# A change to a kernel

A Trainium2 kernel in raw Bass. Each change is traced through the code before it is run; then its result is given, and at the end why.

## The inputs

From the reference program:

~~~python
kernel_name = 'mk_lm_tower_d1_tok_ids1024_r4_c0cdb6'
~~~

The reference program's inputs, by name, type and shape:

~~~text
x: int32 [4, 1024]
L0_tok_coeff_weight: float32 [50257, 4]
L0_tok_base_embed_weight: float32 [4, 256]
L0_tok_lang_bias: float32 [4, 256]
L0_attn_Wv: float32 [256, 256]
L0_attn_bv: float32 [256]
L0_attn_Wo: float32 [256, 256]
L0_attn_bo: float32 [256]
L0_ffn_moe_router: float32 [256, 8]
L0_ffn_moe_w13: float32 [8, 256, 1024]
L0_ffn_moe_w2: float32 [8, 512, 256]
~~~

## The kernel

This version passes the check below. Parts that the changes do not touch are left out, as marked.

~~~python
import math
from contextlib import ExitStack
import concourse.bass as bass
from concourse import mybir
F32 = mybir.dt.float32
BF16 = mybir.dt.bfloat16
F16 = mybir.dt.float16
I32 = mybir.dt.int32
U32 = mybir.dt.uint32
ALU = mybir.AluOpType
ACT = mybir.ActivationFunctionType
X = mybir.AxisListType.X
ds = bass.ds
P = 128
NBATCH, S, D = 4, 1024, 256
T = NBATCH * S
NT = T // P
KT = S // P
H = 16
DK = D // H
NB = 4
NA = NB + 1
E, FF = 8, 512
PART = 32
NSPLIT = 6
HG = H // 4
XR0 = 64
XC0 = XR0 + NA
XROWS = XC0 + NB
QROWS = XROWS + NA * NA
ONE_PAIR = 0x3F803F80
NJ = D // DK
# ... lines 33 to 36 left out
LEAD = 16
# ... lines 38 to 40 left out
XW = D + 2
DE = D + E
SLOTS = T // P
TROWS = 3 * P
# ... lines 45 to 58 stand in the diff
class Parts:
    pass
class Carve:
    def __init__(self, room):
        self.room, self.at = room, 0
    def __call__(self, name, shape, dt=F32):
        size = 2 if dt in (BF16, F16) else 4
        n = math.prod(shape[1:])
        words = -(-n * size // 4)
        view = self.room[0:shape[0], self.at:self.at + words]
        self.at += -(-words // 8) * 8
        assert self.at <= self.room.shape[1], (name, self.at, self.room.shape)
        if dt != F32:
            view = view.bitcast(dt)
        if n * size % 4:
            view = view[:, 0:n]
        if len(shape) > 2:
            names = "abcdef"[0:len(shape) - 1]
            view = view.rearrange(f"p ({' '.join(names)}) -> p {' '.join(names)}", **dict(zip(names[1:], shape[2:])))
        return view
class Chain:
    def __init__(self, eng, sem):
        self.eng, self.sem, self.n = eng, sem, 0
    def __call__(self, instruction):
        self.n += 1
        instruction.then_inc(self.sem, 1)
# ... lines 85 to 91 stand in the diff
    m5T, bv_s = early("m5T", [P, 2, NA]), early("bv_s", [P, 2])
    rep, kmov, m5_rows = early("rep", [P, 2, PART]), early("kmov", [P, 2, H, PART]), early("m5_rows", [P, 2, PART])
    k1, k2, kres = early("k1", [PART, H * PART], BF16), early("k2", [PART, H * PART], BF16), early("kres", [PART, H * PART])
# ... lines 95 to 103 left out
    z_c, xa = xtok[:, :, XC0:XROWS], xtok[:, :, XR0:XC0]
    pool_step = sem("a_pool_step")
    x_in, small_in, wv_in, later_in = sem("x_in"), sem("small_in"), sem("wv_in"), sem("later_in")
    const_ready, gathered = sem("const_ready"), [sem(f"gathered{b}") for b in range(NBATCH)]
    kr_ready, kq_in, kr_copied, kr_saved = sem("kr_ready"), sem("kq_in"), sem("kr_copied"), sem("kr_saved")
    dve_out, pe_step, va_zeroed, xq_set = sem("w_dve_out"), sem("w_pe_step"), sem("va_zeroed"), sem("xq_set")
    submax, exped, xtok_ready, va_ready = sem("submax"), sem("exped"), sem("xtok_ready"), sem("va_ready")
    ak_ready, xT_mm, xT_copied = sem("ak_ready"), sem("xT_mm"), sem("xT_copied")
    ak_mm, ak_copied, xq_copied = sem("ak_mm"), sem("ak_copied"), sem("xq_copied")
    own_mm, own_read, krb_ready = sem("own_mm"), sem("own_read"), sem("krb_ready")
    consts_ready, heads_in = sem("consts_ready"), sem("heads_in")
# ... lines 115 to 124 left out
    h1s, xn, rows = tmp("h1s", [P, 2, 2, DE]), tmp("xn", [P, 2, D]), tmp("rows", [P, 2, 2, XW], I32)
    rows_h, rows_f = rows[:].bitcast(F16), rows[:].bitcast(F32)
    top, top_i, top_f = tmp("top", [P, 2, 8]), tmp("top_i", [P, 2, 8], U32), tmp("top_f", [P, 2, 2])
    picked, chosen = tmp("picked", [P, 4, E]), tmp("chosen", [P, 2, E], BF16)
# ... lines 129 to 134 stand in the diff
    WB = 3
    count_i, tiles = tmp("count_i", [P, E], I32), tmp("tiles", [P, E])
    first = [tmp(f"first{i}", [P, E]) for i in range(4)]
# ... lines 138 to 141 left out
    slot_i, second_i = tmp("slot_i", [P, LCOLS], I32), tmp("second_i", [P, LCOLS], I32)
    te_f = qf[0:1].rearrange("p g q -> p (g q)").bitcast(F32)[:, 0:(E - 1) * LCOLS].rearrange("p (e t) -> p e t", e=E - 1)
    te_sum = tmp("te_sum", [1, LCOLS])
# ... lines 145 to 153 stand in the diff
    w_raw = tmp("w_raw", [P, WB, 2 * FF])
# ... lines 155 to 157 left out
    scores_ready, exp_done, summed = sem("scores_ready"), sem("exp_done"), sem("a_summed")
# ... lines 159 to 162 left out
    h_mm, h_copied, chosen_ready = sem("h_mm"), sem("h_copied"), sem("chosen_ready")
    rank_mm, rank_read, pos_ready = sem("rank_mm"), sem("rank_read"), sem("pos_ready")
# ... lines 165 to 167 left out
    w_in, w_hi, w_lo = [sem(f"w_in{k}") for k in range(WB)], sem("w_hi"), sem("w_lo")
    wo_in, blank_in, ex_in = sem("wo_in"), sem("blank_in"), sem("ex_in")
    router_mm, router_copied = sem("router_mm"), sem("router_copied")
    blk_ready, pair_mm, pair_copied = sem("blk_ready"), sem("pair_mm"), sem("pair_copied")
    near_ready, near_mm = sem("near_ready"), sem("near_mm")
    row_ready, table_in, table_copied, table_turned = sem("row_ready"), sem("table_in"), sem("table_copied"), sem("table_turned")
# ... lines 174 to 179 stand in the diff
    ROWB, NEARB = (0, 3), 3
    LAST = GROUPS - 1
    BC, BCT, PROD, M5T, KMOV, MMASK = range(1, 7)
    ZT, TRI, TOT = 256, 288, 288 + 2 * E
    pieces = []
    for e in range(E):
        for c in range(2):
            pieces.append((w13[e, P * c:P * c + P, :], g.w13_p[:, 0, c, e, :], g.w13_p[:, 1, c, e, :]))
# ... lines 188 to 199 stand in the diff
        return item // GITEMS, item % GITEMS // 8, item % 8 // 4, item % 4
# ... lines 201 to 206 stand in the diff
        out_rows = out[0:T].rearrange("(t p) d -> p t d", p=P)
        x_rows = g.xrows.rearrange("(t p) d -> p t d", p=P)
        def load(n):
            if n >= WB:
                sp.wait_ge(w_lo, n - WB + 1)
            sp.dma_start(raw(n), pieces[n][0]).then_inc(w_in[n % WB], 16)
        def store_h(grp):
            t = tile_of(grp, 0)
            sp.wait_ge(h_copied, 2 * grp + 2)
            sp.dma_start(out_rows[:, t:t + 2], h1s[:, grp % 2, :, 0:D]).then_inc(h_stored[grp % 2], 16)
        def store_x(grp):
            t = tile_of(grp, 0)
            sp.wait_ge(rows_ready, grp + 1)
            sp.dma_start(x_rows[:, t:t + 2], rows[:, grp % 2]).then_inc(x_stored[grp % 2], 16)
        def weights_and_keys():
# ... lines 222 to 231 left out
            sp.dma_start(g.woT_s[:, :, 0:D], ins["woT"].rearrange("(c p) e -> p c e", p=P)).then_inc(later_in, 16)
            sp.dma_start(wo_s, ins["wo"].rearrange("(c p) d -> p c d", p=P)).then_inc(wo_in, 16)
# ... lines 234 to 240 left out
            sp.dma_start(g.resid[XC0:XROWS, :], g.bt_ext[:]).then_inc(ex_in, 16)
        def heads_of_batches():
# ... lines 243 to 268 stand in the diff
                    sp.wait_ge(consts_ready, 1)
                for n in range(TROWS // P):
                    sp.dma_start(g.table[P * n:P * n + P, :], g.blank[:]).then_inc(blank_in, 16)
            if grp >= 1:
# ... lines 273 to 290 stand in the diff
                store_x(LAST)
            tiles_of.turn_x(sp, j % XBUF, j // XBUF + 1)
        if initial:
            sp.wait_ge(heads_in, 16 * (NBATCH - 1))
            sp.wait_ge(kr_saved, 16)
        for k in range(2):
            sp.wait_ge(h_stored[k], 16 * (GROUPS // 2))
            sp.wait_ge(x_stored[k], 16 * (GROUPS // 2))
    def tensor(pe):
        def query_product(grp, half):
# ... lines 301 to 303 left out
            if initial and half == 0 and grp == 1:
                pe.wait_ge(pair_copied, KT // 2)
# ... lines 306 to 310 left out
            pe.matmul(PS[:, UB, :], g.krb[:, b % 2, P * hg:P * hg + P],
                      g.xq[:, S * b + 512 * half:S * b + 512 * half + 512], start=True, stop=True).then_inc(u_mm, 1)
        def scores(u):
            if u >= BUFS:
                pe.wait_ge(exp_done, u - BUFS + 1)
            for i, item in enumerate(unit_items(u)):
                grp, kt, c, slot = place_of(item)
                if item % GITEMS in (0, 4):
                    pe.wait_ge(qf_ready, 2 * grp + 1 + c)
                if initial and item % (HG * GITEMS) == 0:
                    pe.wait_ge(ak_copied, grp // HG + 1)
# ... lines 322 to 325 left out
        def sums(quad):
            grp, kt, c, _ = place_of(4 * quad)
            if quad % GQUADS == 0 and grp >= 1:
                pe.wait_ge(acc_copied, grp)
            if initial and quad % (HG * GQUADS) == 0:
# ... lines 331 to 337 stand in the diff
        def fold(grp):
            pe.wait_ge(acc_copied, grp + 1)
# ... lines 340 to 345 stand in the diff
            batch = preparing(grp, 1)
            if batch is not None:
                pe.wait_ge(xT_copied, 2 * batch + 2)
# ... lines 349 to 361 left out
        def tile_rows(grp, kk):
# ... lines 363 to 371 left out
            else:
                pe.wait_ge(h_copied, 2 * grp + 1)
            pe.matmul(PS[:, UB, 0:DE], g.xT[0:XROWS, P * t:P * t + P], g.resid[:], start=True, stop=False)
            pe.matmul(PS[:, UB, 0:DE], z_blk[:, grp % 2, kk, :], g.pair[:, t % KT, :], start=False, stop=True).then_inc(h_mm, 1)
# ... lines 376 to 379 left out
        def last_rows():
            pe.wait_ge(z_placed, LAST + 1)
            for kk in range(2):
                t = tile_of(LAST, kk)
                pe.matmul(PS[:, ROWB[kk], 0:DE], z_blk[:, LAST % 2, kk, :], g.pair[:, t % KT, :], start=False, stop=True).then_inc(h_mm, 1)
        def slot_table():
# ... lines 386 to 388 left out
            pe.wait_ge(table_copied, 1)
# ... lines 390 to 403 stand in the diff
            tiles_of.wait_rows(pe, j + XBUF)
            tiles_of.down(pe, j % XBUF, j, now)
            tiles_of.up(pe, j % XBUF, j + XBUF, coming)
        def rank(grp):
            pe.wait_ge(chosen_ready, grp + 1)
            pe.wait_ge(u_read, min(2 * grp + 6, 2 * GROUPS))
            batch = preparing(grp + 1, 1)
            if batch is not None:
                pe.wait_ge(xT_copied, 2 * batch + 1)
# ... lines 413 to 505 left out
        def after(quad):
            grp, at = quad // GQUADS, quad % GQUADS
# ... lines 508 to 539 left out
            if at == ready and initial and grp == GROUPS - HG:
                pe.wait_ge(u_read, 2 * grp + 4)
# ... lines 542 to 548 stand in the diff
                turn_tokens(preparing(grp, 1), 1, UB)
            if at == 15 and preparing(grp, 2):
                pe.wait_ge(rank_read, grp)
# ... lines 552 to 556 left out
        if initial:
# ... lines 558 to 561 left out
            pe.wait_ge(kq_in, 16 * NA)
# ... lines 563 to 569 left out
        for u in range(UNITS):
# ... lines 571 to 575 left out
            while 4 * quad + 3 < WIDE * u and 4 * quad + 3 < ITEMS:
# ... lines 577 to 580 left out
                    after(quad)
# ... lines 582 to 589 stand in the diff
        while quad < ITEMS // 4:
# ... lines 591 to 593 left out
        tiles_of.wait_rows(pe, 1)
# ... lines 595 to 597 left out
        tiles_of.wait_rows(pe, 2)
        lead_up(2)
        turn(LAST)
        tiles_of.wait_rows(pe, 3)
# ... lines 602 to 614 left out
    def gpsimd(pool):
        def low(n):
            pool.wait_ge(w_hi, n + 1)
            pool.tensor_tensor(pieces[n][2], raw(n), pieces[n][1], ALU.subtract).then_inc(w_lo, 1)
# ... lines 619 to 626 left out
        def lead_rows():
            for k in range(2):
                pool.wait_ge(noted[k], 64 * ((CUT + 2 - k) // 2))
            pool.wait_ge(lead_row_ready, 1)
# ... lines 631 to 636 stand in the diff
                pool.wait_ge(h_stored[k], 16 * ((CUT + 2 - k) // 2))
                pool.wait_ge(x_stored[k], 16 * ((CUT + 2 - k) // 2))
            for j in range(XBUF):
                tiles_of.gather(pool, j)
        def gather(batch):
            for t in range(KT * batch, KT * batch + KT):
                pool.indirect_dma_start(g.cw[:, t, :], None, ins["coeff"],
# ... lines 644 to 652 stand in the diff
            step(pool.memset(g.xT[0:XR0, 0:S], 0.0))
            step(pool.memset(own_head, 1.0))
            step(pool.affine_select(own_head, own_head, [[1, S]], ALU.is_ge, 0.0, 0, -NR))
            pool.affine_select(own_head, own_head, [[-1, S]], ALU.is_ge, 0.0, NR - 1, NR).then_inc(heads_ready, 1)
# ... lines 657 to 670 left out
            pool.sem_inc(consts_ready, 1)
# ... lines 672 to 688 left out
        for grp in range(GROUPS):
            if preparing(grp, 2) is not None:
# ... lines 691 to 711 stand in the diff
            pool.wait_ge(noted[k], 64 * ((GROUPS - k) // 2))
# ... lines 713 to 718 left out
        for k in range(2):
            pool.wait_ge(h_stored[k], 16 * (GROUPS // 2))
            pool.wait_ge(x_stored[k], 16 * (GROUPS // 2))
    def scalar(act):
        token_units = {(GITEMS * HG * (batch - 1) + 4 * 12) // WIDE: batch for batch in range(1, NBATCH)} if initial else {}
        gap_units = {(GITEMS * (grp + 2) + 4 * 9) // WIDE: grp for grp in range(GROUPS - 2)}
# ... lines 725 to 733 stand in the diff
        def first_tokens():
# ... lines 735 to 737 left out
            for half in range(2):
                act.wait_ge(xT_mm, half + 1)
                act.copy(g.xT[XR0:QROWS, 512 * half:512 * half + 512], PS[XR0:QROWS, half, :]).then_inc(xT_copied, 1)
# ... lines 741 to 744 left out
            act.copy(g.ak[:, 0:S], PS[:, 2, :].bitcast(BF16)).then_inc(ak_copied, 1)
        def last_rows():
# ... lines 747 to 751 left out
            act.copy(rows_h[:, LAST % 2, :, 0:D], xn[:]).then_inc(halved, 1)
        if initial:
            first_tokens()
        for u in range(UNITS):
            act.wait_ge(scores_ready, u + 1)
            if u >= RING:
                act.wait_ge(summed, (WIDE * (u - RING) + WIDE - 1) // 4 + 1)
            n, buf, at = len(unit_items(u)), WIDE * (u % BUFS), WIDE * (u % RING)
# ... lines 760 to 764 left out
                exponents(token_units[u])
# ... lines 766 to 778 stand in the diff
                gap_exp(LAST)
            tiles_of.copy_y(act, j % XBUF, j)
            tiles_of.silu(act, j % XBUF, j + XBUF)
    def vector(dve):
        link = Chain(dve, dve_step)
        def query_features(grp, half):
# ... lines 785 to 792 left out
            if half == 0 and grp >= 2:
                dve.wait_ge(scores_ready, (GITEMS * (grp - 1) - 1) // WIDE + 1)
# ... lines 795 to 816 left out
        def copy_rows(grp, kk):
            dve.wait_ge(h_mm, 2 * grp + kk + 1)
            if kk == 0 and grp >= 2:
                dve.wait_ge(h_stored[grp % 2], 16 * (grp // 2))
            dve.tensor_copy(h1s[:, grp % 2, kk, :], PS[:, ROWB[kk] if grp == LAST else UB, 0:DE]).then_inc(h_copied, 1)
        def choose(grp):
            logit = h1s[:, grp % 2, :, D:DE]
            dve.wait_ge(h_copied, 2 * grp + 2)
# ... lines 825 to 834 left out
        def normalise(grp):
            h = h1s[:, grp % 2, :, 0:D]
# ... lines 837 to 848 stand in the diff
                link(dve.scalar_tensor_tensor(t1[:], y[:], scale, y[:], ALU.mult, ALU.mult))
                link(dve.tensor_tensor(t1[:], t1[:], var[:], ALU.mult))
                link(dve.scalar_tensor_tensor(y[:], t1[:], -3.0, y[:], ALU.add, ALU.mult))
# ... lines 852 to 858 stand in the diff
            h = h1s[:, grp % 2, :, 0:D]
# ... lines 860 to 869 left out
        def last_slots():
# ... lines 871 to 876 left out
            for k in range(4):
                dve.tensor_scalar(row_hot[:, k, :], g.iota_r[:], at_row[:, k:k + 1], None, ALU.is_equal)
                hot = dve.tensor_scalar(tile_hot[:, k, :], g.iota_r[:, 0:LCOLS], at_tile[:, k:k + 1],
# ... lines 880 to 891 stand in the diff
            link(dve.tensor_copy(count_i[:], lead_gap[:]))
            link(dve.tensor_scalar(count_i[:], count_i[:], 7, None, ALU.logical_shift_right))
            link(dve.tensor_copy(full[:], count_i[:]))
            src = full
            for i, step in enumerate((1, 2, 4)):
                dve.tensor_copy(lead_at[i][:, 0:step], src[:, 0:step])
                link(dve.tensor_tensor(lead_at[i][:, step:], src[:, step:], src[:, 0:E - step], ALU.add))
                src = lead_at[i]
            link(dve.tensor_tensor(lead_at[3][:], src[:], full[:], ALU.subtract))
            dve.tensor_scalar(lead_at[0][:, 0:E - 1], lead_at[3][:, 1:E], g.row_no[:], None, ALU.is_le)
            dve.tensor_scalar(taken[:], lead_at[3][:], -1.0, float(LEAD), ALU.mult, ALU.add)
            link(dve.tensor_scalar(lead_gap[:, 0:E - 1], full[:, 0:E - 1], -1.0, float(SLOTS), ALU.mult, ALU.add))
# ... lines 904 to 909 stand in the diff
            link(dve.tensor_tensor(lead_te[:], g.iota_r[0:1, 0:LEAD].unsqueeze(1).to_broadcast([1, E - 1, LEAD]),
# ... lines 911 to 917 stand in the diff
        def lead_slots():
            dve.wait_ge(lead_turned, 1)
            link(dve.tensor_tensor(lead_slot[:], PS[:, UB, 0:LEAD], g.spare_row[:, 0:LEAD], ALU.min))
            dve.tensor_scalar(g.idx_tok[:, 0:LEAD], lead_slot[:], 1, None, ALU.logical_shift_right).then_inc(lead_ready, 1)
            dve.tensor_scalar(lead_second[:], lead_slot[:], 1, None, ALU.bitwise_and).then_inc(lead_ready, 1)
            dve.wait_ge(lead_ready, 2)
            dve.tensor_copy(g.second[:, 0:LEAD], lead_second[:]).then_inc(lead_ready, 1)
# ... lines 925 to 1155 left out
        def router_out():
# ... lines 1157 to 1165 left out
            dve.tensor_copy(g.resid[0:H, :], PS[0:H, UB, 64:64 + DE]).then_inc(router_copied, 1)
# ... lines 1167 to 1182 left out
        if initial:
            dve.scalar_tensor_tensor(g.krb[0:PART, 1, :], k2[:], g.part_c[0:PART, 1:2], kres[:], ALU.mult, ALU.add)
# ... lines 1185 to 1190 stand in the diff
                own_top(preparing(grp - 1, 2), UB)
            if grp == (1 if initial else 0):
# ... lines 1193 to 1203 left out
            if grp >= 1:
# ... lines 1205 to 1216 stand in the diff
                tokens_normal(preparing(grp, 1))
# ... lines 1218 to 1231 left out
            if initial and grp == 0:
# ... lines 1233 to 1242 stand in the diff
            if preparing(grp, 0):
# ... lines 1244 to 1248 left out
            if initial and grp == GROUPS - HG:
# ... lines 1250 to 1257 stand in the diff
        lead_hidden(1)
        place_blocks(LAST)
# ... lines 1260 to 1286 left out
def row_maxima(g, sem, tmp):
    PS = g.PS
    xTr, xtile = tmp("xTr", [P, T]), tmp("xtile", [XROWS, 2, P])
    part, rest = tmp("rm_part", [H, 2, 512], BF16), tmp("rm_rest", [H, 2, 512])
    u_s, rmax = tmp("u_s", [P, HG, 4, P]), tmp("rmax", [P, NT, H])
    kr = tmp("rm_kr", [XC0, H * PART])
    kr_back, back = sem("rm_kr_back"), sem("rm_back")
    zeroed, replicated, u_mm, u_copied = sem("rm_zeroed"), sem("rm_replicated"), sem("rm_u_mm"), sem("rm_u_copied")
# ... lines 1295 to 1304 stand in the diff
        sp.dma_start(kr[XR0:XC0, :], g.kr_rows).then_inc(kr_back, 16)
        sp.wait_ge(replicated, 64)
        sp.wait_ge(kr_back, 16)
    def vector(dve):
        dve.sem_inc(u_copied, FREE)
        dve.sem_inc(maxed, FREE)
# ... lines 1311 to 1316 stand in the diff
                dve.wait_ge(u_mm, t + FREE)
                dve.tensor_copy(xtile[XR0:XC0, 0, :], g.xT[XR0:XC0, ds(t * P, P)]).then_inc(tile_in, 1)
                dve.wait_ge(u_mm, t + 1 + FREE)
                dve.wait_ge(scored, t * H + FREE)
# ... lines 1321 to 1324 left out
                for h in range(H):
                    dve.wait_ge(scored, t * H + h + 1 + FREE)
                    m = 2 + 2 * (h % 2)
                    dve.tensor_reduce(rmax[:, ds(t, 1), h], PS[:, m:m + 2, :].rearrange("p b k -> p (b k)").unsqueeze(1), X, ALU.max).then_inc(maxed, 1)
        dve.wait_ge(maxed, NT * H + FREE)
        dve.tensor_scalar(rmax[:], rmax[:], -1.0, None, ALU.mult).then_inc(negated, 1)
        link = Chain(dve, taken)
# ... lines 1332 to 1334 left out
        for n in range(8):
            dve.wait_ge(turned, n + 1)
            shift = PS[0:H, n, :]
            spread = g.xq[:, S * (n // 2):S * (n // 2) + S].rearrange("p (j r) -> p r j", j=NJ)[:, 32 * (n % 2):32 * (n % 2) + 32, :]
# ... lines 1339 to 1345 left out
    def tensor(pe):
# ... lines 1347 to 1350 left out
        with pe.Fori(0, NBATCH) as b:
            with pe.Fori(0, KT) as q:
                t = b * KT + q
                pe.wait_ge(tile_in, t + 1)
                pe.wait_ge(u_copied, t + FREE)
# ... lines 1356 to 1359 left out
                pe.wait_ge(u_copied, t + 1 + FREE)
                for h in range(H):
                    m = 2 + 2 * (h % 2)
                    pe.wait_ge(maxed, t * H + max(h - 1, 0) + FREE)
# ... lines 1364 to 1371 left out
            last.then_inc(turned, 1)
# ... lines 1373 to 1386 stand in the diff
    up_mm, sp_step = sem("up_mm"), sem("sp_step")
    silu_done, hid_ready, split_step, hid_split = sem("silu_done"), sem("hid_ready"), sem("split_step"), sem("hid_split")
# ... lines 1389 to 1398 left out
    def turn_x(sp, k, round_):
        sp.wait_ge(xs_in[k], 16 * round_ + 16)
        sp.sem_inc(sp_step, 1)
        sp.dma_start_transpose(xsT[:, k], xs[:, k, 0:4 * P]).then_inc(xT_in[k], 16)
    def turn_hidden(sp, k, j):
        sp.wait_ge(hid_split, j + 1)
        sp.sem_inc(sp_step, 1)
# ... lines 1406 to 1426 left out
    def lead_gather(pool, j):
        if j == XBUF:
            pool.sem_inc(y_free, XBUF + 1)
        next_gather(pool, j, 1)
# ... lines 1431 to 1533 left out
    def scalar(act):
        def body(i, last):
            for k in range(XBUF):
# ... lines 1537 to 1540 left out
                elif k == 0:
                    act.wait_ge(hid_turned, 1)
                    act.copy(hidT[XBUF - 1][:, 0:4, :], PS[:, HTB, :].rearrange("p (c r) -> p c r", c=4)).then_inc(hi_ready, 1)
        steps(act, body)
    def vector(dve):
        def body(i, last):
            for k in range(XBUF):
# ... lines 1548 to 1550 left out
                else:
                    dve.wait_ge(hi_ready, 1)
                    dve.tensor_tensor(hidT[k][:, 4:8, :], PS[:, HTB, :].rearrange("p (c r) -> p c r", c=4), hidT[k][:, 0:4, :],
# ... lines 1554 to 1559 stand in the diff
    return x
def tower(nc, ins, out):
    with ExitStack() as whole:
        def held(name, shape, dt=F32):
            return whole.enter_context(nc.sbuf_tensor(name, shape, dt))
        made = {}
        def sem(name):
            if name not in made:
                made[name] = whole.enter_context(nc.semaphore(name))
            return made[name]
        g = Parts()
        g.PS = whole.enter_context(nc.psum_tensor("PS", [P, 8, 512], F32))
        g.xrows = nc.dram_tensor("xrows", (T, XW), I32, kind="Internal").ap()
# ... lines 1573 to 1579 stand in the diff
        g.ident = held("ident", [P, P])
        g.identb = held("identb", [P, P], BF16)
# ... lines 1582 to 1588 left out
        g.part_r, g.part_c, g.row_no = held("part_r", [P, 1]), held("part_c", [P, 2]), held("row_no", [P, 1])
        g.flag, g.more, g.warm = held("flag", [1, 1], I32), held("more", [1, 1], I32), held("warm", [1, 1])
# ... lines 1591 to 1611 stand in the diff
        late = w13_room[:, E - 1:E].rearrange("p e f -> p (e f)")
# ... lines 1613 to 1621 left out
        sp_a, pool_a, dve_a, act_a, pe_a = attention(g, ins, out, sem, Carve(room[:]), Carve(early), Carve(late), True, x_a)
        used = [made[name] for name in made if name != "met" and name not in by_software and not name.startswith("gathered")]
        sp_r, dve_r, pe_r = row_maxima(g, sem, Carve(room[:]))
        x_b = experts(g, out, sem_again)
        sp_b, pool_b, dve_b, act_b, pe_b = attention(g, ins, out, sem_again, Carve(room[:]), Carve(early), Carve(late), False, x_b)
# ... lines 1627 to 1685 left out
~~~

## The check

Each version is built for the chip and then run in the instruction-level simulator with its race detector on. The run must end, and the outputs must be finite and agree with the reference within bounds. A version can fail by a data race, a semaphore race, a deadlock, NaN or inf, wrong values, a read of memory that it has not written, or a refusal by the build. The simulator fills memory that was never written with NaN and refuses most reads of bytes that still belong to an earlier tile.

## Change 1, to the kernel above

~~~diff
--- before.py
+++ after.py
@@ -45,14 +45,15 @@
 FREE = 2
 XBUF = 4
 WIDE, BUFS, RING = 3, 2, 4
-EARLY = 3
+EARLY = 5
 GROUPS = NBATCH * HG
 GITEMS = 4 * 2 * KT
 GQUADS = GITEMS // 4
 ITEMS = GROUPS * GITEMS
 UNITS = -(-ITEMS // WIDE)
-CUT = GROUPS - 3
+CUT = GROUPS - 4
 KEPT = NBATCH - 1
+VALUES = 8 + T // P * PART
 EPS = 1e-5
 ROOM = 11000
 TINY = 1e-30
@@ -85,7 +86,7 @@
         self.eng.wait_ge(self.sem, self.n)
 def attention(g, ins, out, sem, tmp, early, late, initial, tiles_of):
     PS, w13, w2 = g.PS, ins["w13"], ins["w2"]
-    wo_s = g.shared[:, EARLY * 4 * D + RING * WIDE * 512:].rearrange("p (c d) -> p c d", c=2)
+    wo_s = g.wo_s.rearrange("p (c d) -> p c d", c=2)
     base_s, lb_s, cst_s = early("base_s", [NB, D]), early("lb_s", [NB, D]), early("cst_s", [NB, D])
     bt, bc, msum = g.bt_ext[:, 0:D], early("bc", [NB, D]), early("msum", [NB, 2])
     wvT_s, bc_bc = early("wvT_s", [P, 2, D]), early("bc_bc", [P, 2, NB, NB])
@@ -129,6 +130,7 @@
     run = tmp("run", [P, 2, 2, E])
     place, prod = tmp("place", [P, 2, E]), tmp("prod", [P, 2, 2 * E])
     pos, pos_i = tmp("pos", [P, 4]), tmp("pos_i", [P, 2, 4], I32)
+    moments = tmp("moments", [P, 2, 2])
     stats, var, seed = tmp("stats", [P, 2, 6]), tmp("var_h", [P, 2]), tmp("seed", [P, 2], I32)
     mean, spread, y, t1 = tmp("mean", [P, 2]), tmp("spread", [P, 2]), tmp("y", [P, 2]), tmp("t1_h", [P, 2])
     rstd, gap, even = tmp("rstd_h", [P, 2]), tmp("gap", [P, 2, 2, 2]), tmp("even", [P, 2])
@@ -145,9 +147,9 @@
     full, taken, lead_gap = tmp("full", [P, E]), tmp("taken", [P, E]), tmp("lead_gap", [P, E])
     lead_at = [tmp(f"lead_at{i}", [P, E]) for i in range(4)]
     jump, row_from, late_at = tmp("jump", [P, E]), tmp("row_from", [P, 1]), tmp("late_at", [P, E])
-    by_wo = Carve(g.shared[:, EARLY * 4 * D + RING * WIDE * 512:])
-    lead_row, lead_s, lead_f = tmp("lead_row", [P, 1], I32), by_wo("lead_s", [LEAD, P], I32), by_wo("lead_f", [LEAD, P])
-    lead_te, lead_sum = by_wo("lead_te", [1, E - 1, LEAD]), by_wo("lead_sum", [1, LEAD])
+    by_lead = Carve(tiles_of.lead_room)
+    lead_row, lead_s, lead_f = tmp("lead_row", [P, 1], I32), by_lead("lead_s", [LEAD, P], I32), by_lead("lead_f", [LEAD, P])
+    lead_te, lead_sum = by_lead("lead_te", [1, E - 1, LEAD]), by_lead("lead_sum", [1, LEAD])
     lead_slot, lead_second = tmp("lead_slot", [P, LEAD], I32), tmp("lead_second", [P, LEAD], I32)
     late_no, at_tile = tmp("late_no", [P, 2, 2]), tmp("at_tile", [P, 4])
     at_row, at_row_i = tmp("at_row", [P, 4]), tmp("at_row_i", [P, 4], I32)
@@ -174,6 +176,7 @@
     scaled, halved, hot_ready = sem("scaled"), sem("halved"), sem("hot_ready")
     idx_ready, flags_ready, zeroed = sem("idx_ready"), sem("flags_ready"), sem("zeroed")
     kept, lead_row_ready, lead_in = sem("kept"), sem("lead_row_ready"), sem("lead_in")
+    lead_experts = sem("lead_experts")
     lead_copied, lead_turned, lead_ready = sem("lead_copied"), sem("lead_turned"), sem("lead_ready")
     hid_ready, y_copied = sem("hid_ready"), sem("y_copied")
     ACC, UB = 6, 7
@@ -188,12 +191,18 @@
     for e in range(E):
         pieces.append((w2[e].rearrange("(c p) d -> p c d", p=P), g.w2_p[:, 0, :, e, :], g.w2_p[:, 1, :, e, :]))
     W13 = 2 * E
-    BESIDE = W13 + EARLY
+    pieces = pieces[0:W13 - 2] + pieces[W13:W13 + EARLY] + pieces[W13 - 2:W13] + pieces[W13 + EARLY:]
+    SPLIT = W13 - 2 + EARLY
+    BEFORE = GROUPS - HG
     def raw(n):
         piece = w_raw[:, n % WB, :]
-        return piece if n < W13 else piece.rearrange("p (c d) -> p c d", c=4)
+        return piece if len(pieces[n][1].shape) == 2 else piece.rearrange("p (c d) -> p c d", c=4)
     def pieces_of(grp):
-        return range(BESIDE * grp // GROUPS, BESIDE * (grp + 1) // GROUPS)
+        if grp < BEFORE:
+            return range(SPLIT * grp // BEFORE, SPLIT * (grp + 1) // BEFORE)
+        rest, left = len(pieces) - SPLIT, HG - 1
+        at = grp - BEFORE
+        return range(SPLIT + rest * min(at, left) // left, SPLIT + rest * min(at + 1, left) // left)
     def unit_items(u):
         return range(WIDE * u, min(WIDE * u + WIDE, ITEMS))
     def place_of(item):
@@ -201,6 +210,9 @@
     def preparing(grp, step):
         batch = grp // HG + 1
         return batch if initial and grp % HG == step and batch < NBATCH else None
+    def value_rows(t, c):
+        at = 8 + PART * t - 8 * c
+        return g.va[:, at:at + PART]
     def tile_of(grp, kk):
         return KT * (grp // HG) + 2 * (grp % HG) + kk
     def sync(sp):
@@ -243,26 +255,24 @@
             sp.wait_ge(heads_ready, 1)
             for b in range(1, NBATCH):
                 sp.dma_start(g.xT[0:XR0, S * b:S * b + S], g.xT[0:XR0, 0:S]).then_inc(heads_in, 16)
-        def keep_keys():
+        def keep_batches():
             sp.wait_ge(ak_copied, KEPT)
             sp.wait_ge(xq_copied, KEPT)
+            sp.wait_ge(xT_copied, 2 * KEPT)
+            sp.wait_ge(heads_in, 16 * (NBATCH - 1))
             sp.dma_start(g.kept_ak, g.ak[:, 0:S * KEPT]).then_inc(kept, 16)
             sp.dma_start(g.kept_xq, g.xq[:, 0:S * KEPT]).then_inc(kept, 16)
-        def keep_tokens():
-            sp.wait_ge(va_ready, KEPT)
-            sp.wait_ge(xT_copied, 2 * KEPT)
-            sp.wait_ge(heads_in, 16 * (NBATCH - 1))
-            sp.dma_start(g.kept_va, g.va[:, 0:KT * KEPT].rearrange("p t c r -> p (t c r)")).then_inc(kept, 16)
             sp.dma_start(g.kept_xT, g.xT[0:XROWS, 0:S * KEPT]).then_inc(kept, 16)
         if initial:
             weights_and_keys()
         for grp in range(GROUPS):
             for n in pieces_of(grp):
                 load(n)
-            if initial and grp == CUT - 1:
-                keep_keys()
-            if initial and grp == CUT:
-                keep_tokens()
+            if initial and grp == CUT - 2:
+                keep_batches()
+            if grp == LAST:
+                for j in range(XBUF):
+                    tiles_of.turn_x(sp, j, 0)
             if grp == 0:
                 if initial:
                     heads_of_batches()
@@ -273,18 +283,10 @@
                 store_h(grp - 1)
             if grp >= 2:
                 store_x(grp - 2)
-        for n in range(BESIDE, BESIDE + WB):
-            load(n)
-        for j in range(XBUF):
-            tiles_of.turn_x(sp, j, 0)
-        later = iter(range(BESIDE + WB, len(pieces)))
         for j in range(LEAD - XBUF):
             tiles_of.turn_hidden(sp, j % XBUF, j)
             if j == 0:
                 store_x(LAST - 1)
-            for n in later:
-                load(n)
-                break
             if j == 3:
                 store_h(LAST)
             if j == 7:
@@ -331,7 +333,7 @@
                 pe.wait_ge(va_ready, grp // HG + 1)
             pe.wait_ge(exp_done, (4 * quad + 3) // WIDE + 1)
             for slot in range(4):
-                last = pe.matmul(PS[32 * slot:32 * slot + 32, ACC, :], g.va[:, KT * (grp // HG) + kt, c, :],
+                last = pe.matmul(PS[32 * slot:32 * slot + 32, ACC, :], value_rows(KT * (grp // HG) + kt, c),
                                  prob[:, (4 * quad + slot) % (RING * WIDE), :],
                                  start=kt == 0 and c == 0, stop=kt == KT - 1 and c == 1)
             last.then_inc(summed, 1)
@@ -340,6 +342,8 @@
             pe.wait_ge(u_read, min(2 * grp + 4, 2 * GROUPS))
             if grp >= 1:
                 pe.wait_ge(rank_read, grp)
+            if grp == LAST - 1:
+                pe.wait_ge(lead_ready, 1)
             if initial and grp == 0:
                 pe.wait_ge(consts_ready, 1)
                 pe.wait_ge(pair_copied, KT)
@@ -390,14 +394,12 @@
             pe.matmul(PS[:, 0, 0:LCOLS], table_f[:], g.ident[:, 0:LCOLS], start=False, stop=True).then_inc(table_turned, 1)
         def lead_table():
             pe.wait_ge(lead_copied, 1)
-            pe.wait_ge(rank_read, LAST)
+            pe.wait_ge(rank_read, LAST - 1)
             pe.matmul(PS[:, UB, 0:LEAD], lead_f[:], g.ident[0:LEAD, 0:LEAD], start=True, stop=True).then_inc(lead_turned, 1)
         def lead_up(j):
             tiles_of.up(pe, j % XBUF, j, tiles_of.expert(pe, j))
         def lead_step(j):
             now, coming = tiles_of.expert(pe, j), tiles_of.expert(pe, j + XBUF)
-            if j == 0:
-                pe.wait_ge(w_lo, len(pieces))
             if j == 1:
                 pe.wait_ge(rank_read, GROUPS)
             tiles_of.wait_hidden(pe, j)
@@ -542,7 +544,7 @@
                 worst_own()
             if at == (10 if grp == LAST else 14) and grp >= 1:
                 rank(grp - 1)
-            if at == 11 and grp == LAST:
+            if at == 0 and grp == LAST:
                 lead_table()
             if at == 15 and preparing(grp, 1):
                 pe.wait_ge(rank_read, grp)
@@ -582,8 +584,9 @@
                 quad += 1
         if waiting is not None:
             after(waiting)
-        pe.wait_ge(w_lo, W13)
+        pe.wait_ge(w_lo, len(pieces))
         pe.wait_ge(lead_ready, 3)
+        pe.wait_ge(lead_experts, 1)
         pe.wait_ge(exp_done, UNITS - 2)
         tiles_of.wait_rows(pe, 0)
         lead_up(0)
@@ -631,6 +634,7 @@
             pool.indirect_dma_start(lead_s[:], None, g.table,
                                     bass.IndirectOffsetOnAxis(lead_row[0:LEAD].bitcast(U32), 0),
                                     bounds_check=TROWS - 1, oob_is_err=True).then_inc(lead_in, 16)
+        def first_rows():
             pool.wait_ge(zeroed, 1)
             pool.wait_ge(lead_ready, 1)
             for k in range(2):
@@ -644,9 +648,8 @@
                                         bass.IndirectOffsetOnAxis(g.xi[:, t:t + 1].bitcast(U32), 0)).then_inc(gathered[batch], 16)
         def values(batch):
             pool.wait_ge(xtok_ready, batch + 1)
-            for c in range(2):
-                last = pool.tensor_copy(g.va[:, KT * batch:KT * batch + KT, c, 8 * c:8 * c + NA], xa)
-            last.then_inc(va_ready, 1)
+            rows_of = g.va[:, 8:VALUES].rearrange("p (t r) -> p t r", r=PART)
+            pool.tensor_copy(rows_of[:, KT * batch:KT * batch + KT, 0:NA], xa).then_inc(va_ready, 1)
         def constants():
             step = Chain(pool, pool_step)
             own_head = g.xT[0:H, 0:S]
@@ -691,21 +694,23 @@
                 values(preparing(grp, 2))
             if initial and grp == GROUPS - HG:
                 pool.wait_ge(krb_ready, NBATCH)
+            if initial and grp == 1:
+                pool.wait_ge(pair_copied, KT)
+            if grp == BEFORE + 1:
+                pool.wait_ge(h_copied, 2 * BEFORE)
+                if initial:
+                    pool.wait_ge(kept, 48)
+            if grp == CUT + 2:
+                lead_rows()
             for n in pieces_of(grp):
                 pool.wait_ge(w_in[n % WB], 16 * (n // WB + 1))
                 pool.tensor_copy(pieces[n][1], raw(n)).then_inc(w_hi, 1)
                 low(n)
-            if grp == LAST:
-                lead_rows()
+            if grp == CUT + 2:
+                first_rows()
             if grp >= 1:
                 note(grp - 1)
-        for n in range(BESIDE, len(pieces)):
-            low(n)
-            if n == BESIDE:
-                tiles_of.lead_gather(pool, XBUF)
-            if n == BESIDE + 2:
-                tiles_of.lead_gather(pool, XBUF + 1)
-        for j in range(XBUF + 2, 2 * XBUF):
+        for j in range(XBUF, 2 * XBUF):
             tiles_of.lead_gather(pool, j)
         pool.wait_ge(row_ready, 1)
         for k in range(2):
@@ -725,9 +730,6 @@
         def gap_exp(grp):
             act.wait_ge(gap_ready, grp + 1)
             act.activation(gap[:, grp % 2, 1, :], gap[:, grp % 2, 0, :], ACT.Exp).then_inc(gap_done, 1)
-        def high(n):
-            act.wait_ge(w_in[n % WB], 16 * (n // WB + 1))
-            act.copy(pieces[n][1], raw(n)).then_inc(w_hi, 1)
         def exponents(batch):
             act.wait_ge(submax, batch + 1)
             act.activation(g.cw[:, KT * batch:KT * batch + KT], g.cw[:, KT * batch:KT * batch + KT], ACT.Exp).then_inc(exped, 1)
@@ -766,13 +768,9 @@
         gap_exp(GROUPS - 2)
         act.activation(g.warm[0:1, 0:1], g.ident[0:1, 0:1], ACT.Silu)
         act.sem_inc(y_copied, FREE)
-        act.wait_ge(summed, ITEMS // 4)
-        act.wait_ge(w_hi, BESIDE)
+        act.wait_ge(summed, ITEMS // 4 - 1)
         for j in range(XBUF):
-            high(BESIDE + j)
             tiles_of.silu(act, j, j)
-        for n in range(BESIDE + XBUF, len(pieces)):
-            high(n)
         for j in range(LEAD - XBUF):
             if j == 2:
                 last_rows()
@@ -837,12 +835,10 @@
             for kk in range(2):
                 last = dve.bn_stats(stats[:, kk, :], h[:, kk, :])
             link(last)
-            dve.tensor_tensor(mean[:], stats[:, :, 1], stats[:, :, 4], ALU.add)
-            dve.tensor_tensor(var[:], stats[:, :, 2], stats[:, :, 5], ALU.add)
-            link(dve.tensor_tensor(spread[:], stats[:, :, 1], stats[:, :, 4], ALU.subtract))
-            link(dve.tensor_tensor(spread[:], spread[:], spread[:], ALU.mult))
-            link(dve.tensor_scalar(spread[:], spread[:], 0.25, EPS, ALU.mult, ALU.add))
-            link(dve.scalar_tensor_tensor(var[:], var[:], 1.0 / D, spread[:], ALU.mult, ALU.add))
+            for kk in range(2):
+                last = dve.bn_aggr(moments[:, kk, :], stats[:, kk, :])
+            link(last)
+            link(dve.tensor_scalar(var[:], moments[:, :, 1], EPS, None, ALU.add))
             link(dve.tensor_scalar(seed[:], var[:].bitcast(I32), 1, None, ALU.logical_shift_right))
             link(dve.tensor_scalar(y[:].bitcast(I32), seed[:], -1.0, 1597463007.0, ALU.mult, ALU.add))
             for scale in (1.0, 0.25, 0.0625):
@@ -852,7 +848,7 @@
             dve.tensor_tensor(spread[:], top[:, :, 1], top[:, :, 0], ALU.subtract)
             link(dve.tensor_scalar(rstd[:], y[:], -0.125, None, ALU.mult))
             dve.tensor_tensor(gap[:, grp % 2, 0, :], spread[:], rstd[:], ALU.mult).then_inc(gap_ready, 1)
-            link(dve.scalar_tensor_tensor(mean[:], mean[:], -0.5, rstd[:], ALU.mult, ALU.mult))
+            link(dve.scalar_tensor_tensor(mean[:], moments[:, :, 0], -1.0, rstd[:], ALU.mult, ALU.mult))
             if grp == LAST:
                 dve.sem_inc(scaled, 1)
         def normal_rows(grp):
@@ -880,12 +876,13 @@
                                         late_no[:, k // 2, k % 2:k % 2 + 1], ALU.is_equal, ALU.mult)
             hot.then_inc(hot_ready, 1)
         def rows_cleared():
+            if initial:
+                dve.wait_ge(kept, 48)
+            dve.memset(tiles_of.rows, 0.0).then_inc(zeroed, 1)
+            dve.sem_inc(hid_ready, FREE)
+        def late_numbers():
             t = tile_of(LAST, 0)
             dve.tensor_scalar(late_no[:], g.pair_no[:, t:t + 2, :].rearrange("p t k -> p k t"), float(-4 * T), None, ALU.add)
-            if initial:
-                dve.wait_ge(kept, 64)
-            dve.memset(tiles_of.rows, 0.0).then_inc(zeroed, 1)
-            dve.sem_inc(hid_ready, FREE)
         def lead_tiles():
             count = run[:, (CUT + 1) % 2, 0, :]
             link(dve.tensor_tensor(lead_gap[:], count, g.expert_base[:], ALU.subtract))
@@ -904,6 +901,7 @@
             link(dve.tensor_tensor(lead_gap[:, 0:E - 1], lead_gap[:, 0:E - 1], lead_at[0][:, 0:E - 1], ALU.mult))
             link(dve.reduce_sum(lead_gap[:, E - 1:E], lead_gap[:, 0:E - 1], X))
             dve.tensor_tensor(lead_row[:], lead_gap[:, E - 1:E], g.row_no[:], ALU.add).then_inc(lead_row_ready, 1)
+        def lead_counts():
             link(dve.scalar_tensor_tensor(taken[:], taken[:], 0.0, full[:], ALU.max, ALU.min))
             dve.tensor_tensor(jump[:, 0:E - 1], taken[:, 1:E], taken[:, 0:E - 1], ALU.subtract)
             dve.tensor_tensor(row_from[:], g.row_no[:], taken[:, 0:1], ALU.add)
@@ -911,7 +909,7 @@
                                    lead_at[3][0:1, 1:E].unsqueeze(2).to_broadcast([1, E - 1, LEAD]), ALU.is_ge))
             link(dve.tensor_scalar(jump[:, 0:E - 1], jump[:, 0:E - 1], float(SLOTS), None, ALU.add))
             link(dve.tensor_reduce(lead_sum[:], lead_te[:].rearrange("p e t -> p t e"), X, ALU.add))
-            dve.tensor_copy(g.tile_expert[:, 1:LEAD + 1], lead_sum[:])
+            dve.tensor_copy(g.tile_expert[:, 1:LEAD + 1], lead_sum[:]).then_inc(lead_experts, 1)
         def lead_copy():
             dve.wait_ge(lead_in, 16)
             dve.tensor_copy(lead_f[:], lead_s[:]).then_inc(lead_copied, 1)
@@ -1185,6 +1183,8 @@
             dve.memset(g.resid[:], 0.0)
             pairs_first()
         for grp in range(GROUPS):
+            if grp == LAST:
+                lead_slots()
             if preparing(grp - 1, 1):
                 tokens_out(preparing(grp - 1, 1), 1)
             if preparing(grp - 1, 2):
@@ -1205,12 +1205,10 @@
                 place_blocks(grp - 1)
             if grp >= 2:
                 places_out(grp - 2)
-            if grp == LAST:
-                lead_tiles()
             if grp >= 1:
                 copy_rows(grp - 1, 0)
-            if grp == LAST:
-                rows_cleared()
+            if grp == CUT + 2:
+                lead_tiles()
             if preparing(grp, 0):
                 tokens_shifted(preparing(grp, 0))
             if preparing(grp, 1):
@@ -1233,10 +1231,11 @@
                 pairs_last()
             if grp >= 2:
                 weigh(grp - 2)
+            if grp == CUT + 2:
+                rows_cleared()
+                lead_counts()
             if grp == LAST:
-                lead_copy()
                 rank_read_out(grp - 1)
-                lead_slots()
                 places_out(grp - 1)
                 normalise(grp - 1)
                 normal_rows(grp - 1)
@@ -1250,8 +1249,11 @@
                 flag_out()
             if 1 <= grp < LAST:
                 rank_read_out(grp - 1)
+            if grp == CUT + 2:
+                lead_copy()
             dve.wait_ge(summed, GQUADS * (grp + 1))
             dve.tensor_scalar(acc_s[:], PS[:, ACC, :], TINY, None, ALU.add).then_inc(acc_copied, 1)
+        late_numbers()
         lead_hidden(0)
         weigh(LAST - 1)
         fold_out(LAST)
@@ -1295,10 +1297,9 @@
     tile_in, scored, maxed, negated = sem("rm_tile_in"), sem("rm_scored"), sem("rm_maxed"), sem("rm_negated")
     turned, taken = sem("rm_turned"), sem("rm_taken")
     def sync(sp):
-        for there, here in ((g.ak[:, 0:S * KEPT], g.kept_ak), (g.xq[:, 0:S * KEPT], g.kept_xq), (g.xT[0:XROWS, 0:S * KEPT], g.kept_xT),
-                            (g.va[:, 0:KT * KEPT].rearrange("p t c r -> p (t c r)"), g.kept_va)):
+        for there, here in ((g.ak[:, 0:S * KEPT], g.kept_ak), (g.xq[:, 0:S * KEPT], g.kept_xq), (g.xT[0:XROWS, 0:S * KEPT], g.kept_xT)):
             sp.dma_start(there, here).then_inc(back, 16)
-        sp.wait_ge(back, 64)
+        sp.wait_ge(back, 48)
         sp.wait_ge(zeroed, 2)
         for k in range(4):
             sp.dma_start(xTr[32 * k:32 * k + NA, :], g.xT[XR0:XC0, 0:T]).then_inc(replicated, 16)
@@ -1311,6 +1312,7 @@
         dve.memset(xTr[:], 0.0).then_inc(zeroed, 1)
         dve.memset(u_s[:], 0.0).then_inc(zeroed, 1)
         dve.wait_ge(zeroed, 2)
+        dve.wait_ge(back, 48)
         with dve.Fori(0, NBATCH) as b:
             with dve.Fori(0, KT) as q:
                 t = b * KT + q
@@ -1373,14 +1375,15 @@
     return sync, vector, tensor
 def experts(g, out, sem):
     PS = g.PS
-    tail = Carve(g.shared[:, E * 4 * D:])
     by_keys, by_queries = Carve(g.ak[:, 0:S * KEPT].bitcast(F32)), Carve(g.xq[:, 0:S * KEPT].bitcast(F32))
-    by_tokens, by_values = Carve(g.xT_room[:, 0:S * KEPT]), Carve(g.va[:, 0:KT * KEPT].rearrange("p t c r -> p (t c r)"))
+    by_units = Carve(g.ring)
     xs_w, xsT = by_queries("xs", [P, XBUF, XW], I32), by_keys("xsT", [P, XBUF, 4, P], F16)
     xs, rows = xs_w[:].bitcast(F16), by_queries.room[:, 0:XBUF * XW]
-    hid, act_s = tail("hid", [P, FF]), by_keys("act_s", [P, FF])
-    halves, y_s = by_tokens("halves", [P, XBUF, 2, FF], BF16), by_tokens("y_s", [P, XBUF, D])
-    hidT = [by_values(f"hidT{k}", [P, 8, P], BF16) for k in range(XBUF - 1)] + [tail("hidT3", [P, 8, P], BF16)]
+    hidT = [by_units(f"hidT{k}", [P, 8, P], BF16) for k in range(3)] + [by_keys("hidT3", [P, 8, P], BF16)]
+    halves = by_units("halves", [P, XBUF, 2, FF], BF16)
+    hid, act_s = by_units("hid", [P, FF]), by_units("act_s", [P, FF])
+    y_s = by_units("y_s", [P, XBUF, D])
+    lead_room = by_queries("lead", [P, 400])
     weight = by_queries("weight", [P, 2])
     xs_in, hT_in = [sem(f"xs_in{k}") for k in range(XBUF)], [sem(f"hT_in{k}") for k in range(XBUF)]
     y_out = [sem("y_out0"), sem("y_out1")]
@@ -1554,6 +1557,7 @@
                                       ALU.subtract).then_inc(lo_ready, 1)
         steps(dve, body)
     x = Parts()
+    x.lead_room = lead_room
     x.rows, x.turn_x, x.turn_hidden, x.gather, x.lead_gather = rows, turn_x, turn_hidden, gather, lead_gather
     x.expert, x.wait_rows, x.wait_hidden, x.up, x.down, x.silu, x.copy_y, x.hidden, x.halved = expert, wait_rows, wait_hidden, up, down, silu, copy_y, hidden, halved
     x.sync, x.gpsimd, x.vector, x.scalar, x.tensor = sync, gpsimd, vector, scalar, tensor
@@ -1573,7 +1577,6 @@
         g.kr_rows = nc.dram_tensor("kr_rows", (NA, H * PART), F32, kind="Internal").ap()
         g.kept_ak = nc.dram_tensor("kept_ak", (P, S * KEPT), BF16, kind="Internal").ap()
         g.kept_xq = nc.dram_tensor("kept_xq", (P, S * KEPT), BF16, kind="Internal").ap()
-        g.kept_va = nc.dram_tensor("kept_va", (P, KT * KEPT * 2 * PART), F32, kind="Internal").ap()
         g.kept_xT = nc.dram_tensor("kept_xT", (XROWS, S * KEPT), F32, kind="Internal").ap()
         g.slots = nc.dram_tensor("slots", (TROWS * P, 1), I32, kind="Internal").ap()
         g.table = g.slots.rearrange("(a b) o -> a (b o)", b=P)
@@ -1591,21 +1594,23 @@
         g.idx_tok, g.second = held("idx_tok", [P, ECOLS], I32), held("second", [P, ECOLS])
         g.tile_expert = held("tile_expert", [1, ECOLS + 1], I32)
         g.iota_e = g.iota_r[:, 0:E]
-        g.shared = held("shared", [P, EARLY * 4 * D + RING * WIDE * 512 + 2 * D])
-        g.ring = g.shared[:, EARLY * 4 * D:EARLY * 4 * D + RING * WIDE * 512]
+        shared = held("shared", [P, (EARLY - 1) * 4 * D + 2 * D + 2 * DE + T])
+        apiece = Carve(shared[:])
+        apiece("w2_first", [P, (EARLY - 1) * 4 * D])
+        g.wo_s, g.woT_s, g.xT_room = apiece("wo_s", [P, 2 * D]), apiece("woT_s", [P, 2, DE]), apiece("xT", [P, T])
+        g.ring = held("ring", [P, RING * WIDE * 512])
         g.pair, g.resid = held("pair", [P, KT, DE]), held("resid", [XROWS, DE])
-        g.xT_room = held("xT", [P, T])
         g.xT = g.xT_room[0:QROWS]
-        g.woT_s, g.bt_ext, g.bcT = held("woT_s", [P, 2, DE]), held("bt_ext", [NB, DE]), held("bcT", [P, 2, NB])
+        g.bt_ext, g.bcT = held("bt_ext", [NB, DE]), held("bcT", [P, 2, NB])
         g.rt_s, g.bo_col, g.bo_s = held("rt_s", [P, 2, E]), held("bo_col_s", [P, 2]), held("bo_s", [1, D])
         g.m_rep, g.j_mask = held("m_rep", [P, H, NA]), held("j_mask", [P, 2, NJ])
         g.krb, g.pat, g.xq = held("krb", [P, 2, H * PART], BF16), held("pat", [H, H * PART], BF16), held("xq", [P, T], BF16)
         g.ak = held("ak", [P, T], BF16)
-        g.va = held("va", [P, NT, 2, PART])
+        g.va = held("va", [P, VALUES])
         g.xi, g.cw, g.vb = held("xi", [P, NT], I32), held("cw", [P, NT, NB]), held("vb", [P, NB * NB])
         w13_room = held("w13_p", [P, E, 4 * FF])
         g.w13_p = w13_room[:].rearrange("p e f -> p (e f)").bitcast(BF16).rearrange("p (e w c f) -> p w c e f", e=E, w=2, c=2)
-        g.w2_p = g.shared[:, 0:E * 4 * D].bitcast(BF16).rearrange("p (e w c d) -> p w c e d", w=2, c=4, e=E)
+        g.w2_p = shared[:, 0:E * 4 * D].bitcast(BF16).rearrange("p (e w c d) -> p w c e d", w=2, c=4, e=E)
         room = held("room", [P, ROOM])
         met = sem("met")
         early = w13_room[:, 0:E - 1].rearrange("p e f -> p (e f)")
~~~

### Trace

1. Hunks in order.
- Constants: `EARLY` 3→5, `CUT` 13→12, `VALUES` = 8+32·32 = 1032.
- `wo_s` comes from `g.wo_s`. `moments` is new, and `by_lead` sits on `tiles_of.lead_room`. Semaphore `lead_experts` is new.
- `pieces` is reordered, with a new `raw` and `pieces_of`. `value_rows` is new.
- Sync: one `keep_batches` at group 10 (three DMAs, `kept` 48); `turn_x` moves into group 15; the late loads go.
- PE: sums read `value_rows`; `fold(14)` waits `lead_ready`; `lead_table` moves to at 0; the waits before `lead_up(0)` change.
- Pool: `lead_rows` is split, `values` is one copy, new waits at groups 1 and 13, all pieces inside the loop.
- ACT: `high` goes, and the `summed` wait is 255.
- DVE: `bn_aggr`; lead work moves to group 14; `lead_slots` to the start of 15; `late_numbers` after the loop.
- `row_maxima`: `back` 48, waited on by DVE too. Experts' buffers are re-carved over ring, ak and xq. `shared` now holds w2, wo, woT and xT; ring stands alone; va is flat.

2. Value windows. Pool writes tile t at 8+32t..12+32t. `value_rows(t,0)` starts at 8+32t, so xa is in columns 0..4. `value_rows(t,1)` starts at 32t, so xa is in columns 8..12, and its columns 0..7 are the previous tile's last 8 padding words. For t=31, c=0 the end is 8+992+32 = 1032. That matches the old two copies if va is zeroed; the zeroing line is left out, but `va_zeroed` still exists and the old layout needed zero padding as well. One `va_ready` increment per batch remains.

3. Piece counts. There are 24 pieces and SPLIT=19. Groups 0..11 take 0..18: group 0 takes 0, group 1 takes 1,2, group 11 takes 17,18. Then group 12 takes 19, group 13 takes 20,21, group 14 takes 22,23 and group 15 none. Indices 14..18 are w2 e0..4, 19,20 are w13 e7, and 21..23 are w2 e5..7. `raw` picks its shape by rank: w13 slices are rank 2, w2 slices rank 3. Load 23 waits `w_lo` 21; pool ends group 13 at 22. No block.

4. Overlap in `shared`. w2_first is words 0..4095, wo_s 4096..4607, woT_s 4608..5135, xT 5136..9231; the total 4096+512+528+4096 = 9232 fits exactly. w2 e4 (4096..5119) lands on wo/woT at group 11. Are those still read? Pool waits `pair_copied, KT` at group 1, after the pair products; other readers would be in left-out setup lines. e5..e7 end at 8191, xT column 3055, below batch 3's first column 3072. Among the readers of batches 0..2 are the residual matmuls of groups 0..11 and the keep DMA. Pool at group 13 waits `h_copied` 24 and `kept` 48 before piece 21. Closed by those two waits.

5. The faster early pieces. Counting the printed `early` carve, with the printed setup tiles at 8-word rounding, k1, k2 and kres fall near words 2752..3775, inside w13 e1. Piece 2 now writes e1 at group 1, not 2. The krb line using k2 and kres precedes `pairs_first()` on DVE, and pool waits all `pair_copied` first. Late room (e7) is still written in groups 12 and 13, after `krb_ready, NBATCH`.

6. `keep_batches` at group 10 needs ak, xq and xT of batches 0..2. Batch 2 is prepared in groups 4..7, so there is no cycle. Batch 3 writes lie outside the saved columns. `row_maxima` restores three regions, and DVE waits 48 before reading xT. va is no longer overwritten, so dropping its save is consistent.

7. Carves. by_queries has 1536 words: xs 1032, lead 400, weight 8, total 1440. lead uses 128+128+112+16 = 384 of 400. by_keys: 1024+512 = 1536, exact. by_units: 3·512 + 2048 + 512 + 512 + 1024 = 5632 of 6144.

8. Ring against the last sums. Quad 255 reads slots 0..3, words 0..2047. ACT starts after `summed` 255, that is quads 0..254. Does silu hit a live slot? act_s is words 4096..4607, slot 8, last read by quad 254. hidT and halves (0..3583) do overlap slots 0..3, but `hid` is produced by DVE in `lead_hidden(0)`, after DVE waited `summed` 256. A halves writer must follow hid. Its line is left out.

9. Lead counts. CUT=12: `run[:, 1, 0]` holds the count after group 12, made by `rank_read_out(12)` at the end of DVE group 13. `noted` waits 7·64 and 6·64 cover groups 0..12, exactly those issued before pool group 14. h and x store waits 7 and 6 likewise; `store_x(12)` is issued in sync group 14, not blocked by loads (step 3). 3328 tokens give 6656 entries, ample for 16 full tiles after at most 8 partial ones.

10. Deadlock walk, groups 14 and 15. DVE 14: `lead_tiles` increments `lead_row_ready`; pool gathers `lead_s`; DVE `lead_copy` passes, then the acc copy. PE sums quad 240 only after `acc_copied` 15, then `lead_table` with `lead_copied` 1 and `rank_read` 14 (group 13's readout, end of DVE 14). DVE 15 opens with `lead_slots`, which raises `lead_ready`; pool `first_rows` passes; `turn_x` in sync 15 gets `xs_in`. Does anything DVE needs before that come after `turn_x`? `copy_rows(14)` needs store_h(12), issued in sync 13. No. `fold(14)` waits `lead_ready` 1; a fold placed ahead of at 0's `lead_table` would cycle, but its position is left out.

11. Bank 7. At at 0 of group 15, rank(13) ran at 14 of group 14 after `u_read` 32, and `rank_read` 14 shows its result read. No query product remains. The next user, fold(14), waits `lead_ready`, raised after the `min` has read the bank. Rank(14) comes at 10. Ordered.

12. Lead buffers on xq. Pool's gather follows `kept` 48; DVE's memset and `lead_te` follow its own `kept` wait. In the second pass xq batches 0..2 are last read by group 11. Table writes by `note(13)` come after `first_rows`, whose `lead_ready` wait follows `lead_in`. `tile_expert` is guarded by `lead_experts`, and all weights by `w_lo` 24.

13. Statistics. `bn_aggr` gives mean and variance; var+EPS equals the old M2/D plus 0.25·spread² plus EPS. The mean factor turns from -0.5 on a sum to -1.0 on a mean. Linked before use. `late_no` is written before `lead_hidden(0)` and read much later on DVE.

14. Space: old 9728+4096+528+2048 = 16400 words, new 9232+6144+1032 = 16408, 32 bytes more. `moments` adds 8 words to a room whose fill cannot be formed.

15. No fault is found in the printed lines. The riskiest new access is w2 e5..e7 over the live xT, closed by `pool.wait_ge(h_copied, 2 * BEFORE)` with `kept` 48; next is `lead_table` ahead of fold(14). The forecast is a pass, with residual doubt in the unseen fold position, late readers of woT, and space.

Verdict before the run: it passes the check (chance of passing: 77 in 100).

### Result

The version passed the check. It also gave the right result on a Trainium2 chip.

## Why change 1 passed

A near version read memory that it had not written, or went out of bounds:

~~~text
RuntimeError: Attempt to read data for sbuf tensor tile_expert (id: 27) accessed memory that's uninitialized
~~~

From that version to this one:

~~~diff
--- before.py
+++ after.py
@@ -177,4 +177,5 @@
     idx_ready, flags_ready, zeroed = sem("idx_ready"), sem("flags_ready"), sem("zeroed")
     kept, lead_row_ready, lead_in = sem("kept"), sem("lead_row_ready"), sem("lead_in")
+    lead_experts = sem("lead_experts")
     lead_copied, lead_turned, lead_ready = sem("lead_copied"), sem("lead_turned"), sem("lead_ready")
     hid_ready, y_copied = sem("hid_ready"), sem("y_copied")
@@ -586,4 +587,5 @@
         pe.wait_ge(w_lo, len(pieces))
         pe.wait_ge(lead_ready, 3)
+        pe.wait_ge(lead_experts, 1)
         pe.wait_ge(exp_done, UNITS - 2)
         tiles_of.wait_rows(pe, 0)
@@ -908,5 +910,5 @@
             link(dve.tensor_scalar(jump[:, 0:E - 1], jump[:, 0:E - 1], float(SLOTS), None, ALU.add))
             link(dve.tensor_reduce(lead_sum[:], lead_te[:].rearrange("p e t -> p t e"), X, ALU.add))
-            dve.tensor_copy(g.tile_expert[:, 1:LEAD + 1], lead_sum[:])
+            dve.tensor_copy(g.tile_expert[:, 1:LEAD + 1], lead_sum[:]).then_inc(lead_experts, 1)
         def lead_copy():
             dve.wait_ge(lead_in, 16)
@@ -1232,4 +1234,5 @@
             if grp == CUT + 2:
                 rows_cleared()
+                lead_counts()
             if grp == LAST:
                 rank_read_out(grp - 1)
@@ -1251,5 +1254,4 @@
             dve.wait_ge(summed, GQUADS * (grp + 1))
             dve.tensor_scalar(acc_s[:], PS[:, ACC, :], TINY, None, ALU.add).then_inc(acc_copied, 1)
-        lead_counts()
         late_numbers()
         lead_hidden(0)
~~~

The weakest place is the expert number that PE takes through `tiles_of.expert(pe, j)`, whose body is left out. In the near version `lead_counts()` stood after the DVE group loop, behind the `summed` wait for 256 and the last `acc_s` copy. PE's listed waits before `lead_up(0)` (`w_lo`, `lead_ready` 3, `exp_done`) need none of that. `lead_slots()` already raises `lead_ready` to 3 at the start of DVE's group 15. PE could therefore reach `lead_up(0)` with columns 1 to 16 of `tile_expert` unwritten. The message names `tile_expert` as uninitialized; the reader is likely `lead_up(0)`.

The passing version makes two changes. `lead_counts()` runs in group `CUT + 2`, which is 14, and the copy into `g.tile_expert[:, 1:LEAD + 1]` carries `.then_inc(lead_experts, 1)`, for which PE waits with `pe.wait_ge(lead_experts, 1)`. Whether either alone is enough: not run. Before change 1 the write sat in `lead_tiles()`, ahead of `lead_slots()` on the same engine, so `lead_ready` 3 came later.

The deciding rule, that a cross-engine read waits for the write to complete, for example on an increment attached to the producing instruction or, as with `lead_ready` before change 1, to a later compute instruction of the same engine, comes from the Trainium skill (PSUM – Partial Sum Buffer); the message confirms the unwritten read.

The trace in hindsight. The forecast was right. Step 12 touched the deciding place with "`tile_expert` is guarded by `lead_experts`", but did not trace why `lead_ready` 3 would fall short with `lead_counts()` after the DVE group loop, and step 15 ranked other accesses as riskiest. The recounts hold: pieces 22 and 23 in group 14, `shared` 9232 words, `by_units` 5632 of 6144, lead buffers 384 of 400, 32 bytes of growth. Steps 2 (zeroing of `va`), 4 (readers of wo and woT), 8 (writer of `halves`) and 10 (place of `fold`) rested on left-out lines; step 14 could not form the room's total. The pass settles space, the fold cycle and the values for the run checked.

To carry over. When a producer's steps are split so that one output is written later than the increments its consumer already waits on, check each output separately: the consumer needs a wait that covers that output's own last write, for example on an increment carried by that write or by a later compute instruction of the same engine, or the write has to move ahead of the increments already waited on.
